# A change to a kernel

A Trainium2 kernel in Tile for eight cores. Each change is traced through the code before it is run; then its result is given, and at the end why.

## The inputs

From the reference program:

~~~python
kernel_name = 'mk_flamingo_gated_d1_seqx_r2_031799'
~~~

The reference program's inputs, by name, type and shape, before any split over the cores:

~~~text
x: bfloat16 [4, 1024, 512]
ctx_1024: bfloat16 [4, 1024, 512]
g_xattn: bfloat16 [1]
g_ffn: bfloat16 [1]
L0_xattn_Wq: bfloat16 [512, 512]
L0_xattn_bq: bfloat16 [512]
L0_xattn_Wk: bfloat16 [512, 512]
L0_xattn_bk: bfloat16 [512]
L0_xattn_Wv: bfloat16 [512, 512]
L0_xattn_bv: bfloat16 [512]
L0_xattn_Wo: bfloat16 [512, 512]
L0_xattn_bo: bfloat16 [512]
L0_ffn_router_w: bfloat16 [16, 512]
L0_ffn_router_b: bfloat16 [16]
L0_ffn_w1: bfloat16 [16, 512, 2048]
L0_ffn_b1: bfloat16 [16, 2048]
L0_ffn_w2: bfloat16 [16, 2048, 512]
L0_ffn_b2: bfloat16 [16, 512]
~~~

## The kernel

This version passes the check below. Parts that the changes do not touch are left out, as marked.

~~~python
import numpy as np
import ml_dtypes
from concourse.libnrt import PhysicalAddress
from concourse.replica_groups import get_dma_mask_from_physical, logical_to_physical_core_id
import concourse.bass as bass
from concourse import mybir
from concourse.kernels.custom_comms.mesh import tile_mesh_allgather_device, tile_mesh_alltoall_device
F32 = mybir.dt.float32
BF16 = mybir.dt.bfloat16
I32 = mybir.dt.int32
U32 = mybir.dt.uint32
ALU = mybir.AluOpType
ACT = mybir.ActivationFunctionType
AX = mybir.AxisListType
GROUPS = [list(range(8))]
P = 128
D = 512
NT = 4096
TPC = 512
TT = 4
E = 16
CAP = 640
NB = CAP // P
SA = 256
SB = CAP - SA
DFF = 2048
FC = DFF // P
SC = 32.0 ** -0.5
def input_shard_spec():
    return {
        "L0_ffn_w1": (("core_a", "core_b", "hbm"), None, None),
        "L0_ffn_b1": (("core_a", "core_b", "hbm"), None),
# ... lines 33 to 39 stand in the diff
    c[:, 128:256] = np.arange(128)[None, :]
# ... lines 41 to 47 stand in the diff
        for h in range(6):
            c[r * 6 + h, 420 + h] = 1.0
    tok = np.zeros((8 * 128, TT, 2), np.float32)
    for r in range(8):
        for t in range(TT):
            ids = (t // 2) * 2048 + r * 256 + (t % 2) * 128 + np.arange(128)
            tok[r * 128:(r + 1) * 128, t, 0] = ids // 16 * 16
            tok[r * 128:(r + 1) * 128, t, 1] = ids % 16
    msk = np.zeros((8, 2, 8, 128), np.float32)
# ... lines 57 to 59 left out
def kernel(tc, ins, outs):
# ... lines 61 to 67 left out
    pid = nc.partition_id()
    with tc.tile_pool(name="flg", bufs=1) as flg:
        fl = flg.tile([1, 1], I32, name="fl")
        with tc.manual_schedule():
            bad = fast_body(tc, nc, ins, x_d, ctx_d, out_d, pid, fl)
        with tc.If(bad > 0):
            safe_body(tc, nc, ins, x_d, ctx_d, out_d, pid)
def fast_body(tc, nc, ins, x_d, ctx_d, out_d, pid, fl):
    cc_np, tok_np, msk_np = const_tables()
    c_d = nc.inline_tensor(cc_np)
    b_d = nc.inline_tensor(np.concatenate([np.eye(128), np.triu(np.ones((128, 128)), 1)], 1).astype(ml_dtypes.bfloat16))
    tok_d = nc.inline_tensor(tok_np)
    msk_d = nc.inline_tensor(msk_np)
    V_, G_, S_, T_ = nc.vector, nc.gpsimd, nc.scalar, nc.tensor
    with (
        tc.tile_pool(name="cst", bufs=1) as cst,
        tc.tile_pool(name="wts", bufs=1) as wts,
        tc.tile_pool(name="act", bufs=1) as act,
        tc.tile_pool(name="wrk", bufs=2) as wrk,
        tc.tile_pool(name="drm", bufs=1, space=bass.MemoryType.DRAM) as drm,
    ):
        NYA, NYB = 4096, 6144
        x2m = drm.tile([2, 256, D], BF16, name="x2m")
        x2a = drm.tile([NT, D], BF16, name="x2a")
        ymA = drm.tile([2, SA, D], BF16, name="ymA")
        ymB = drm.tile([6, P, D], BF16, name="ymB")
        ya = drm.tile([NYA + NYB, D], BF16, name="ya")
        cntR = act.tile([16, E + 1], F32, name="cntR")
# ... lines 96 to 102 stand in the diff
            cm = tc.tile_pool(name=name, bufs=bufs, **kw)
            return cm, cm.__enter__()
        PS = dict(space=bass.MemoryType.PSUM, reuse_waits="tile")
        psS_cm, psS = pool("psS", 2, **PS)
        psA_cm, psA = pool("psA", 1, **PS)
        psM_cm, psM0 = pool("psM", 3, **PS)
        cur = {"m": psM0}
        def misc(shape, dt):
            return cur["m"].tile(shape, dt, name="mps")
        sem_i = [0]
        def send(dst, src, **kw):
            cc = cur["cc"]
            sem = cc.sems[sem_i[0]]
            sem_i[0] += 1
            inc = cc.remote_dma_broadcast_einops(dst, src, remote_sem=sem, **kw)
            cc.wait_inc(sem, inc, acquire=[dst])
        hp = pid % 2
        hc = hp * 256
        pair = (pid // 2) * 1024
        own, oth = pid * TPC, pair + 512 - hp * 512
        x_sb = st1.tile([P, 8, D], BF16, name="x_sb")
        cf = cst.tile([P, CW], F32, name="cf")
        ctxT = st1.tile([P, 4, 1024], BF16, name="ctxT")
        raw = {n: st1.tile([P, 2, D], BF16, name="raw" + n) for n in ("Wk", "Wq")}
        WT = {n: st1.tile([P, 4, 256], BF16, name="T_" + n) for n in ("Wk", "Wq", "Wv")}
        WT["Wo"] = act.tile([P, 4, D], BF16, name="T_Wo")
        cb = cst.tile([P, 2 * P], BF16, name="cb")
        def load_x(eng, blk):
            r0 = (own if blk % 2 else oth) + (blk // 2) * 256
            eng.dma_start(out=x_sb[:, 2 * blk:2 * blk + 2, :], in_=x_d[bass.ds(r0, 256), :].rearrange("(t p) d -> p t d", p=P))
        load_x(S_, 0)
        S_.dma_start(out=cb[:], in_=b_d[:, :])
        for n in ("Wk", "Wq"):
            S_.dma_start(out=raw[n][:, 0, :], in_=ins["L0_xattn_" + n][bass.ds(hc, P), :])
        for c in range(4):
            nc.sync.dma_start_transpose(out=ctxT[:, c, :], in_=ctx_d[bass.ds(pair, 1024), c * P:(c + 1) * P])
        for c in range(4):
            nc.sync.dma_start_transpose(out=WT["Wv"][:, c, :], in_=ins["L0_xattn_Wv"][bass.ds(hc, 256), c * P:(c + 1) * P])
        for n in ("Wk", "Wq"):
            nc.sync.dma_start(out=raw[n][:, 1, :], in_=ins["L0_xattn_" + n][bass.ds(hc + P, P), :])
        for c in range(4):
            nc.sync.dma_start_transpose(out=WT["Wo"][:, c, :], in_=ins["L0_xattn_Wo"][:, bass.ds((hc if c < 2 else 256 - hc) + (c % 2) * P, P)])
        load_x(nc.sync, 2)
        load_x(nc.sync, 3)
        nc.sync.dma_start(out=cf[:], in_=c_d[:, :])
        brows = cst.tile([36, P], BF16, name="brows")
        G_.dma_start(out=brows[0:2, :], in_=ins["L0_xattn_bq"][bass.ds(hc, 256)].rearrange("(a p) -> a p", p=P))
        G_.dma_start(out=brows[2:4, :], in_=ins["L0_xattn_bk"][bass.ds(hc, 256)].rearrange("(a p) -> a p", p=P))
        G_.dma_start(out=brows[4:36, :], in_=ins["L0_ffn_b1"].rearrange("e (a p) -> (e a) p", p=P))
        gg = cst.tile([P, 2], BF16, name="gg")
        G_.dma_start(out=gg[:, 0:1], in_=ins["g_xattn"].unsqueeze(0).to_broadcast([P, 1]))
        G_.dma_start(out=gg[:, 1:2], in_=ins["g_ffn"].unsqueeze(0).to_broadcast([P, 1]))
        bvb = cst.tile([P, 256], BF16, name="bvb")
        G_.dma_start(out=bvb[:], in_=ins["L0_xattn_bv"][bass.ds(hc, 256)].unsqueeze(0).to_broadcast([P, 256]))
        load_x(G_, 1)
        bob = cst.tile([P, D], BF16, name="bob")
        rbb = cst.tile([P, E], BF16, name="rbb")
        rw = cst.tile([E, D], BF16, name="rw")
        b2b = cst.tile([P, 2, D], BF16, name="b2b")
        tokf = cst.tile([P, TT, 2], F32, name="tokf")
        mskf = cst.tile([16, P], F32, name="mskf")
        w1s = wts.tile([P, 2, 4, DFF], BF16, name="w1s")
        w2s = wts.tile([P, 2, FC, D], BF16, name="w2s")
        ident = cb[:, 0:P]
        tri = cb[:, P:2 * P]
        identf = cf[:, 0:128]
        iota = cf[:, 128:256]
        ones = cst.tile([P, P], BF16, name="ones")
        V_.memset(ones[:], 1.0)
        ones_f = cst.tile([P, 1], F32, name="ones_f")
        V_.memset(ones_f[:], 1.0)
        eb = cst.tile([P, 2], F32, name="eb")
        V_.memset(eb[:], 2.718281828459045)
        mhalf = cst.tile([P, 2], F32, name="mhalf")
        V_.memset(mhalf[:], -0.5)
        tg = cst.tile([P, 2], F32, name="tg")
        bobt = st1.tile([P, D], F32, name="bobt")
        def tg_init():
            S_.activation(out=tg[:], in_=gg[:], func=ACT.Tanh)
            G_.tensor_scalar(out=bobt[:], in0=bob[:], scalar1=tg[:, 0:1], scalar2=None, op0=ALU.mult)
        def transpose_g(n, g, evac):
            ps = misc([P, 4, P], BF16)
            for c in range(4):
                T_.transpose(ps[:, c, :], raw[n][:, g, c * P:(c + 1) * P], ident)
            evac(out=WT[n][:, :, g * P:(g + 1) * P], in_=ps[:])
        bcol = cst.tile([P, 36], F32, name="bcol")
        rwT = cst.tile([P, 4, E], BF16, name="rwT")
        xnT = st1.tile([P, 4, 1024], BF16, name="xnT")
        xr = act.tile([P, TT, D], F32, name="xr")
        QT = st1.tile([P, 2, 1024], BF16, name="QT")
        KT = st1.tile([P, 2, 1024], BF16, name="KT")
        V = st1.tile([P, 8, 256], BF16, name="V")
        AT = act.tile([P, 2, TPC], BF16, name="AT")
        def ln1_stats(h):
            mv = wrk.tile([P, 2, 2], F32, name="mv")
            for i in range(2):
                st = wrk.tile([P, 6], F32, name="bnst", bufs=4)
                V_.bn_stats(out=st[:], in_=x_sb[:, 2 * h + i, :])
                V_.bn_aggr(out=mv[:, i, :], in_=st[:])
            ve = wrk.tile([P, 2], F32, name="ve")
            V_.tensor_scalar(out=ve[:], in0=mv[:, :, 1], scalar1=1e-5, scalar2=None, op0=ALU.add)
            rs = wrk.tile([P, 2], F32, name="rs")
            G_.tensor_tensor(out=rs[:], in0=ve[:], in1=mhalf[:], op=ALU.pow)
            return mv, rs
        def ln1_apply(h, mv, rs, i):
            t = 2 * h + i
            xn = st1.tile([P, D], BF16, name="xn", bufs=4)
            (G_ if h > 1 else V_).tensor_scalar(out=xn[:], in0=x_sb[:, t, :], scalar1=mv[:, i, 0:1], scalar2=rs[:, i:i + 1], op0=ALU.subtract, op1=ALU.mult)
            return xn
        def xn_transpose(t, xn, evac):
            ps = misc([P, 4, P], BF16)
            for c in range(4):
                T_.transpose(ps[:, c, :], xn[:, c * P:(c + 1) * P], ident)
            evac(out=xnT[:, :, t * P:(t + 1) * P], in_=ps[:])
        def k_proj(g, h, ps=None):
            ps = misc([P, 512], F32)
            for c in range(4):
                T_.matmul(ps[:], lhsT=WT["Wk"][:, c, g * P:(g + 1) * P], rhs=ctxT[:, c, h * 512:(h + 1) * 512], start=(c == 0), stop=(c == 3))
            V_.tensor_scalar(out=KT[:, g, h * 512:(h + 1) * 512], in0=ps[:], scalar1=bcol[:, 2 + g:3 + g], scalar2=None, op0=ALU.add)
        def q_proj(g, h):
            ps = misc([P, 256], F32)
            for c in range(4):
                T_.matmul(ps[:], lhsT=WT["Wq"][:, c, g * P:(g + 1) * P], rhs=xnT[:, c, h * 256:(h + 1) * 256], start=(c == 0), stop=(c == 3))
            V_.tensor_scalar(out=QT[:, g, h * 256:(h + 1) * 256], in0=ps[:], scalar1=bcol[:, g:g + 1], scalar2=None, op0=ALU.add)
        def v_proj(kt):
            ps = misc([P, 256], F32)
            for c in range(4):
                T_.matmul(ps[:], lhsT=ctxT[:, c, kt * P:(kt + 1) * P], rhs=WT["Wv"][:, c, :], start=(c == 0), stop=(c == 3))
# ... lines 231 to 233 left out
        wide = ones[:].unsqueeze(1).to_broadcast([P, 4, P])
        def keep_busy(n):
            ps = misc([P, 4, P], F32)
            for _ in range(n):
                T_.matmul(ps[:], lhsT=ones[:], rhs=wide, start=True, stop=True)
# ... lines 239 to 247 left out
        bps = misc([P, 36], BF16)
        T_.transpose(bps[:], brows[:], ident[0:36, 0:36])
        V_.tensor_copy(out=bcol[:], in_=bps[:])
        k_proj(0, 0)
        q_proj(0, 0)
        G_.dma_start(out=bob[:], in_=ins["L0_xattn_bo"].unsqueeze(0).to_broadcast([P, D]))
        G_.dma_start(out=rbb[:], in_=ins["L0_ffn_router_b"].unsqueeze(0).to_broadcast([P, E]))
        G_.dma_start(out=rw[:], in_=ins["L0_ffn_router_w"])
        G_.dma_start(out=b2b[:], in_=ins["L0_ffn_b2"].unsqueeze(0).to_broadcast([P, 2, D]))
        G_.dma_start(out=tokf[:].rearrange("p t v -> p (t v)"), in_=tok_d[bass.ds(pid * 128, 128), :])
        G_.dma_start(out=mskf[:], in_=msk_d[bass.ds(pid * 16, 16), :])
# ... lines 259 to 266 left out
        ext = act.tile([P, 2, 2, 256], F32, name="ext")
        def guard(h):
            lim = wrk.tile([P, 2], F32, name="lim")
            V_.tensor_reduce(out=lim[:], in_=ext[:, h], axis=AX.X, op=ALU.add)
            ok = wrk.tile([P, 1], F32, name="ok")
            V_.tensor_scalar(out=ok[:], in0=lim[:, 1:2], scalar1=1e25, scalar2=None, op0=ALU.is_le)
            V_.scalar_tensor_tensor(out=M[:, 2 * h:2 * h + 2, E], in0=lim[:, 0:1].to_broadcast([P, 2]), scalar=1e30, in1=ok[:].to_broadcast([P, 2]), op0=ALU.is_le, op1=ALU.mult)
# ... lines 274 to 282 stand in the diff
            V_.scalar_tensor_tensor(out=nb[:], in0=nt[:, 0, 0:E], scalar=float(CAP), in1=na[:], op0=ALU.min, op1=ALU.subtract)
# ... lines 284 to 290 stand in the diff
            return u // 16, (i % 2 if u < 16 else i // 2), (i // 2 if u < 16 else i % 2), u % 4
        def scores(u, j):
            h, qb, g, kp = unit(u)
            sp = psS.tile([P, 2, 2, 256], F32, name="sps")
            for k in range(2):
                kt = 2 * kp + k
                for i in range(2):
                    b = 32 * (2 * j + i)
                    T_.matmul(sp[:, i, k, :], lhsT=KT[b:b + 32, g, kt * P:(kt + 1) * P], rhs=QT[b:b + 32, g, (2 * h + qb) * 256:(2 * h + qb + 1) * 256],
                              start=(k == 0), stop=True, skip_group_check=(k == 1))
            pt = st1.tile([P, 2, 2, 256], BF16, name="pt", bufs=6)
            S_.activation(out=pt[:], in_=sp[:], func=ACT.Exp, scale=SC)
            pts.setdefault(u, []).append(pt)
        def avsm(u):
            h, qb, g, kp = unit(u)
            if kp == 0:
                acc[0] = psA.tile([P, 2, 256], F32, name="acc")
            a = acc[0]
            pt = pts.pop(u)
            for k in range(2):
                kt = 2 * kp + k
                for hd in range(4):
                    T_.matmul(a[32 * hd:32 * hd + 32, 0, :], lhsT=V[:, kt, (4 * g + hd) * 32:(4 * g + hd) * 32 + 32], rhs=pt[hd // 2][:, hd % 2, k, :],
                              start=(kt == 0), stop=(kt == 7), skip_group_check=True)
                for hd in range(4):
                    T_.matmul(a[32 * hd:32 * hd + 32, 1, :], lhsT=ones[:, 0:32], rhs=pt[hd // 2][:, hd % 2, k, :],
                              start=False, stop=(kt == 7), skip_group_check=True)
            if kp == 3:
                ac = st1.tile([P, 2, 256], F32, name="ac", bufs=2)
                V_.tensor_copy(out=ac[:], in_=a[:])
                def norm(ac=ac, g=g, h=h, i=(u // 4) % 4, dst=(AT[:, g, h * 256:(h + 1) * 256] if qb else AO[h][:, g, :])):
                    r = st1.tile([P, 256], F32, name="rsm", bufs=2)
                    V_.reciprocal(out=r[:], in_=ac[:, 1, :])
                    (V_ if i == 3 else G_).tensor_tensor(out=dst, in0=ac[:, 0, :], in1=r[:], op=ALU.mult)
                    for m, v in ((0, ac[:, 1, :]), (1, r[:])):
                        if i == 0:
                            G_.tensor_copy(out=ext[:, h, m, :], in_=v)
                        else:
                            (V_ if i == 3 else G_).tensor_tensor(out=ext[:, h, m, :], in0=ext[:, h, m, :], in1=v, op=ALU.add)
# ... lines 330 to 336 stand in the diff
        M = act.tile([P, TT, E + 1], BF16, name="M")
        Mc = act.tile([P, 3, E], BF16, name="Mc")
        x2fs = {}
        x2Ts = {}
        def o_proj(t):
            ps = misc([P, 512], F32)
            for g in range(4):
                src = AT[:, g, t * P:(t + 1) * P] if g < 2 else AR[t // 2][:, g - 2, (t % 2) * P:(t % 2 + 1) * P]
                T_.matmul(ps[:], lhsT=src, rhs=WT["Wo"][:, g, :], start=(g == 0), stop=(g == 3))
            V_.scalar_tensor_tensor(out=xr[:, t, :], in0=ps[:], scalar=tg[:, 0:1], in1=xr[:, t, :], op0=ALU.mult, op1=ALU.add)
            st = wrk.tile([P, 6], F32, name="bnst", bufs=4)
            V_.bn_stats(out=st[:], in_=xr[:, t, :])
            mv = wrk.tile([P, 2], F32, name="mv2")
            V_.bn_aggr(out=mv[:], in_=st[:])
            ve = wrk.tile([P, 1], F32, name="ve2")
            V_.tensor_scalar(out=ve[:], in0=mv[:, 1:2], scalar1=1e-5, scalar2=None, op0=ALU.add)
            rs = wrk.tile([P, 1], F32, name="rs2")
            G_.tensor_tensor(out=rs[:], in0=ve[:], in1=mhalf[:, 0:1], op=ALU.pow)
            return mv, rs
        def ln2_apply(t, mv, rs):
            x2f = wrk.tile([P, D], F32, name="x2f")
            V_.tensor_scalar(out=x2f[:], in0=xr[:, t, :], scalar1=mv[:, 0:1], scalar2=rs[:], op0=ALU.subtract, op1=ALU.mult)
            x2h = wrk.tile([P, 2, D], BF16, name="x2h")
            V_.tensor_copy(out=x2h[:, 0, :], in_=x2f[:])
            nc.sync.dma_start(out=x2m[t // 2, (t % 2) * P:(t % 2 + 1) * P, :], in_=x2h[:, 0, :])
            V_.tensor_tensor(out=x2h[:, 1, :], in0=x2f[:], in1=x2h[:, 0, :], op=ALU.subtract)
            x2fs[t] = x2h
        def x2_transpose(t):
            tp = misc([P, 8, P], BF16)
            for c in range(8):
                T_.transpose(tp[:, c, :], x2fs[t][:, c // 4, (c % 4) * P:(c % 4 + 1) * P], ident)
            x2T = wrk.tile([P, 8, P], BF16, name="x2T")
            V_.tensor_copy(out=x2T[:], in_=tp[:])
            x2Ts[t] = x2T
        def router(h):
            lp = misc([P, 2, E], F32)
            for i in range(2):
                for c in range(8):
                    T_.matmul(lp[:, i, :], lhsT=x2Ts[2 * h + i][:, c, :], rhs=rwT[:, c % 4, :], start=(i == 0 and c == 0), stop=(c == 7), skip_group_check=True)
            lg = wrk.tile([P, 2, E], F32, name="lg")
            V_.tensor_tensor(out=lg[:], in0=lp[:], in1=rbb[:].unsqueeze(1).to_broadcast([P, 2, E]), op=ALU.add)
            idxu = wrk.tile([P, 2, 8], U32, name="idxu")
# ... lines 379 to 382 left out
            V_.tensor_tensor(out=oh[:, hs], in0=iota[:, 0:E].unsqueeze(1).unsqueeze(1).to_broadcast([P, 2, 2, E]),
                             in1=idxf[:, hs, :].unsqueeze(3).to_broadcast([P, 2, 2, E]), op=ALU.is_equal)
            V_.tensor_tensor(out=M[:, hs, 0:E], in0=oh[:, hs, 0, :], in1=oh[:, hs, 1, :], op=ALU.add)
            if h == 0:
                G_.tensor_copy(out=Mc[:, 0, :], in_=M[:, 0, 0:E])
                G_.tensor_tensor(out=Mc[:, 1, :], in0=M[:, 0, 0:E], in1=M[:, 1, 0:E], op=ALU.add)
            else:
                G_.tensor_tensor(out=Mc[:, 2, :], in0=Mc[:, 1, :], in1=M[:, 2, 0:E], op=ALU.add)
        def x2_send(h):
            send(x2a[h * 2048:(h + 1) * 2048, :].flatten(), x2m[h].flatten(), repeat="R c -> S (R c)")
        def counts(h):
            cps = misc([1, E + 1], F32)
            for i in range(2):
                T_.matmul(cps[:], lhsT=ones[:, 0:1], rhs=M[:, 2 * h + i, :], start=(i == 0), stop=(i == 1))
            cnt = wrk.tile([1, E + 1], F32, name="cnt")
            V_.tensor_copy(out=cnt[:], in_=cps[:])
            send(cntR[8 * h:8 * h + 8, :], cnt[:], repeat="R p c -> S (R p) c")
        aA = act.tile([P, TT, 2], F32, name="aA")
        isA = act.tile([P, TT, 2], F32, name="isA")
        tmpA = act.tile([P, TT, 2, E], F32, name="tmpA")
        def pos_a():
            pp = misc([P, 2, E], F32)
# ... lines 405 to 415 left out
            hi = wrk.tile([P, 2, 2], F32, name="hia")
# ... lines 417 to 419 left out
        def table_oh(hi, lo, nt, nh):
# ... lines 421 to 428 left out
            for v in range(2):
                h = wrk.tile([P, 4, 2, 48], BF16, name=f"ohv{v}", bufs=1)
                (G_ if v else V_).tensor_tensor(out=h[:, 0:nt, :, 0:rows], in0=ohx[:, 0:2 * nt, 0:rows].rearrange("p (t k) r -> p t k r", k=2),
                                                in1=tokf[:, 0:nt, v:v + 1].unsqueeze(3).to_broadcast([P, nt, 2, rows]), op=ALU.mult)
                hv.append(h)
            return hv, ohl
        def table(hv, ohl, nt, nh):
            rows = 8 * nh
            Tp = misc([rows, P], F32)
            for t in range(nt):
                for k in range(2):
                    for v in range(2):
                        T_.matmul(Tp[:], lhsT=hv[v][:, t, k, 0:rows], rhs=ohl[:, 2 * t + k, :], start=(t == 0 and k == 0 and v == 0), stop=(t == nt - 1 and k == 1 and v == 1))
            Ts = wrk.tile([48, P], F32, name="Ts")
            V_.tensor_copy(out=Ts[0:rows], in_=Tp[:])
            Ta = Tas[0 if nh == 4 else 1]
            send(Ta[0:rows], Ts[0:rows], rearrange="R (S h) l -> S (R h) l")
            return Ta
        def gather_idx(Ta, nh, col):
            rows = 8 * nh
            ip = misc([P, nh], F32)
            T_.matmul(ip[:], lhsT=Ta[0:rows, :], rhs=cf[0:rows, col:col + nh], start=True, stop=True)
            idg = wrk.tile([P, 6], I32, name="idg")
            V_.tensor_scalar(out=idg[:, 0:nh], in0=ip[:], scalar1=float(NT - 1), scalar2=None, op0=ALU.min)
            return idg
        def gather_x(idg, nh, src):
            xgs = []
            for b in range(nh):
                xg = wrk.tile([P, D], BF16, name="xg", bufs=6)
                G_.indirect_dma_start(out=xg[:], out_offset=None, in_=src, in_offset=bass.IndirectOffsetOnAxis(ap=idg[:, b:b + 1], axis=0))
                xgs.append(xg)
            return xgs
        def x_block(xg, XT, b, nb, evac):
            ps = misc([P, 4, P], BF16)
            for c in range(4):
                T_.transpose(ps[:, c, :], xg[:, c * P:(c + 1) * P], ident)
            evac(out=XT[:, b // nb, :, (b % nb) * P:(b % nb + 1) * P], in_=ps[:])
        def rw_prep():
            rps = misc([P, 4, E], BF16)
            for c in range(4):
                T_.transpose(rps[:, c, :], rw[:, c * P:(c + 1) * P], ident[0:E, 0:E])
            V_.tensor_copy(out=rwT[:], in_=rps[:])
        def xr_init(t):
            G_.tensor_tensor(out=xr[:, t, :], in0=bobt[:], in1=x_sb[:, 4 * (t // 2) + 2 + t % 2, :], op=ALU.add)
        fill = {u: [] for u in range(-1, 40)}
        def at(u, f, *a):
            fill[u].append((f, a))
        lnb = {}
        def lnb_stats(blk):
            lnb[blk] = ln1_stats(blk)
        def lnb_a(blk, i):
            lnb[blk, i] = ln1_apply(blk, *lnb[blk], i)
        def lnb_x(blk, i):
            xn_transpose(2 * blk + i, lnb[blk, i], vcopy)
        def xchg(h):
            cc = cur["cc"]
            sem = cc.sems[sem_i[0]]
            sem_i[0] += 1
            for arm in tc.SwitchCoreId([mybir.EngineType.Pool], n=256):
                rank = arm.logical % 8
                me, peer = [logical_to_physical_core_id(arm.logical - rank + r, arm.node_id_4) for r in (rank, rank ^ 1)]
                to = PhysicalAddress.from_phys(peer, node_id=arm.node_id_4)
                mask = get_dma_mask_from_physical(me, peer)
# ... lines 492 to 498 stand in the diff
        at(1, tg_init)
        for i in range(2):
            at(1, lnb_x, 1, i)
        at(2, q_proj, 0, 1)
        at(5, transpose_g, "Wk", 1, vcopy)
        at(5, transpose_g, "Wq", 1, vcopy)
        at(6, k_proj, 1, 0)
# ... lines 506 to 510 left out
        for blk in (2, 3):
            for i in range(2):
                at(3 * blk + 2 + i, lnb_a, blk, i)
                at((11 if blk == 2 else 15) + i, lnb_x, blk, i)
# ... lines 515 to 519 left out
        at(14, open_cc)
        at(14, xchg, 0)
        at(20, q_proj, 0, 3)
        at(24, q_proj, 1, 3)
        at(28, xchg, 1)
        st = {}
        def ochain(t):
            st["ln", t] = o_proj(t)
# ... lines 528 to 542 stand in the diff
            st["Ta"] = table(*st["hla"], 2, 4)
        def s_idxa():
            st["idg"] = gather_idx(st["Ta"], 4, 416)
        def s_gath():
            st["xgA"] = gather_x(st["idg"], 4, x2a[0:2048, :])
        at(26, s_posa)
        at(28, s_taba)
        at(31, s_idxa)
# ... lines 551 to 557 left out
        for u in range(32):
            for f, a in fill[u]:
# ... lines 560 to 568 left out
        avsm(31)
        for cm in (psM_cm, psA_cm, psS_cm, st1_cm):
            cm.__exit__(None, None, None)
        psH_cm, psH = pool("psH", 3, **PS)
        psY_cm, psY = pool("psY", 2, **PS)
        psO_cm, cur["m"] = pool("psO", 3, **PS)
        st2_cm = tc.tile_pool(name="st2", bufs=1, reuse_waits="tile")
        st2 = st2_cm.__enter__()
# ... lines 577 to 583 stand in the diff
            hp = psH.tile([P, 512], F32, name="hp")
            for c in range(4):
                T_.matmul(hp[:, 0:n], lhsT=w1s[:, e, c, f * P:(f + 1) * P], rhs=XT[:, e, c, :], start=(c == 0), stop=(c == 3))
            S_.activation(out=hTs[e][:, f, 0:n], in_=hp[:, 0:n], func=ACT.Gelu, bias=bcol[:, 4 + e * FC + f:5 + e * FC + f])
        def mm2(e, s, dst):
            yp = psY.tile([P, 512], F32, name="yp")
            for f in range(FC):
                T_.matmul(yp[:], lhsT=hTs[e][:, f, s * P:(s + 1) * P], rhs=w2s[:, e, f, :], start=(f == 0), stop=(f == FC - 1))
            yb = wrk.tile([P, D], BF16, name="yb")
            V_.tensor_tensor(out=yb[:], in0=yp[:], in1=b2b[:, e, :], op=ALU.add)
            nc.sync.dma_start(out=dst, in_=yb[:])
# ... lines 595 to 601 left out
        lchain(2)
        lchain(3)
        for f in range(0, 5):
            mm1(0, f, XTA, SA)
        x2_transpose(2)
        mm1(0, 5, XTA, SA)
        mm1(0, 6, XTA, SA)
        x2_transpose(3)
        for f in range(7, 10):
            mm1(0, f, XTA, SA)
        guard(1)
        router(1)
        for f in range(10, 14):
            mm1(0, f, XTA, SA)
        counts(1)
        x2_send(1)
        for f in range(14, 16):
# ... lines 619 to 645 stand in the diff
            V_.tensor_scalar(out=isA[:, 0:2, :], in0=aA[:, 0:2, :], scalar1=float(SA), scalar2=None, op0=ALU.is_lt)
            inB = sm4("inB")
            V_.scalar_tensor_tensor(out=inB[:], in0=b[:], scalar=float(SB), in1=kept[:], op0=ALU.is_lt, op1=ALU.mult)
            V_.tensor_tensor(out=inB[:], in0=inB[:], in1=isA[:], op=ALU.is_gt)
            g1 = sm4("g1b")
            V_.tensor_scalar(out=g1[:], in0=b[:], scalar1=128.0, scalar2=None, op0=ALU.is_ge)
            blk = sm4("blk")
            V_.scalar_tensor_tensor(out=blk[:], in0=b[:], scalar=256.0, in1=g1[:], op0=ALU.is_ge, op1=ALU.add)
            lo = sm4("lob")
            V_.scalar_tensor_tensor(out=lo[:], in0=blk[:], scalar=-128.0, in1=b[:], op0=ALU.mult, op1=ALU.add)
            hi = sm4("hib")
            V_.scalar_tensor_tensor(out=hi[:], in0=idxf[:], scalar=3.0, in1=blk[:], op0=ALU.mult, op1=ALU.add)
            dr = sm4("dr")
            V_.tensor_scalar(out=dr[:], in0=inB[:], scalar1=-1000.0, scalar2=1000.0, op0=ALU.mult, op1=ALU.add)
            V_.tensor_tensor(out=hi[:], in0=hi[:], in1=dr[:], op=ALU.add)
            st["b"] = (b, blk, kept, inB)
            return hi, lo
        def rows_and_gates():
            b, blk, kept, inB = st["b"]
            tb = act.tile([P, TT, 2, E], F32, name="tmpB")
            rA, rB = sm4("rA"), sm4("rB")
            V_.tensor_tensor(out=tb[:], in0=oh[:], in1=cf[:, 384:400].unsqueeze(1).unsqueeze(1).to_broadcast([P, TT, 2, E]), op=ALU.mult)
            V_.tensor_reduce(out=rA[:], in_=tb[:], axis=AX.X, op=ALU.add)
            V_.tensor_tensor(out=rA[:], in0=rA[:], in1=aA[:], op=ALU.add)
            keptA = sm4("keptA")
            V_.tensor_tensor(out=keptA[:], in0=isA[:], in1=kept[:], op=ALU.mult)
            V_.tensor_tensor(out=rA[:], in0=rA[:], in1=keptA[:], op=ALU.mult)
# ... lines 673 to 679 stand in the diff
            V_.tensor_tensor(out=dv[:], in0=vals[:, :, 1], in1=vals[:, :, 0], op=ALU.subtract)
            ev = act.tile([P, TT], F32, name="ev")
            for i in range(2):
                G_.tensor_tensor(out=ev[:, 2 * i:2 * i + 2], in0=eb[:], in1=dv[:, 2 * i:2 * i + 2], op=ALU.pow)
            gt = sm4("gt")
            den = act.tile([P, TT], F32, name="den")
            V_.tensor_scalar(out=den[:], in0=ev[:], scalar1=1.0, scalar2=None, op0=ALU.add)
            V_.reciprocal(out=gt[:, :, 0], in_=den[:])
            V_.tensor_tensor(out=gt[:, :, 1], in0=gt[:, :, 0], in1=ev[:], op=ALU.mult)
            gk = sm4("gk")
            V_.tensor_tensor(out=gk[:], in0=gt[:], in1=kept[:], op=ALU.mult)
            dn2 = act.tile([P, TT], F32, name="dn2")
            V_.tensor_reduce(out=dn2[:], in_=gk[:], axis=AX.X, op=ALU.add)
# ... lines 693 to 695 left out
            V_.tensor_tensor(out=gw[:], in0=gk[:], in1=rd2[:].unsqueeze(2).to_broadcast([P, TT, 2]), op=ALU.mult)
            V_.tensor_scalar(out=gw[:], in0=gw[:], scalar1=tg[:, 1:2], scalar2=None, op0=ALU.mult)
        ohb = table_oh(*pos_b(), 4, 6)
        for f in range(5, 15):
            mm1(1, f, XTA, SA)
        TaB = table(*ohb, 4, 6)
        mm1(1, 15, XTA, SA)
        mm2(0, 0, ymA[0, 0:P, :])
        idB = gather_idx(TaB, 6, 420)
        xgB = gather_x(idB, 6, x2a[:, :])
        mm2(0, 1, ymA[0, P:2 * P, :])
        send(ya[0:2048, :].flatten(), ymA[0].flatten(), repeat="R c -> S (R c)")
        for b in range(6):
            x_block(xgB[b], XTB, b, 3, vcopy)
            if b == 2:
                mm2(1, 0, ymA[1, 0:P, :])
        mm2(1, 1, ymA[1, P:2 * P, :])
        send(ya[2048:4096, :].flatten(), ymA[1].flatten(), repeat="R c -> S (R c)")
        rows_and_gates()
        flag()
        for e in range(2):
            for f in range(16):
# ... lines 718 to 757 stand in the diff
def safe_tables():
    c = np.zeros((128, 410), np.float32)
    c[:, 0:128] = np.arange(128)[None, :]
    c[:, 128:256] = np.triu(np.ones((128, 128)), 1)
    c[:, 256:384] = np.eye(128)
    for h in range(10):
        for r in range(8):
            c[r * 10 + h, 384 + h] = 1.0
    c[:, 394:410] = np.arange(16)[None, :] * CAP
    tok = np.zeros((8 * 128, TT), np.float32)
    for r in range(8):
        for t in range(TT):
            tok[r * 128:(r + 1) * 128, t] = r * TPC + t * 128 + np.arange(128)
    msk = np.zeros((8 * 8, 128), np.float32)
# ... lines 772 to 774 left out
def safe_body(tc, nc, ins, x_d, ctx_d, out_d, pid):
# ... lines 776 to 779 left out
    with (
        tc.tile_pool(name="cst", bufs=1) as cst,
        tc.tile_pool(name="wts", bufs=1) as wts,
        tc.tile_pool(name="act", bufs=1) as act,
        tc.tile_pool(name="wrk", bufs=3) as wrk,
        tc.tile_pool(name="sml", bufs=4) as sml,
        tc.tile_pool(name="psS", bufs=2, space=bass.MemoryType.PSUM) as psS,
        tc.tile_pool(name="psA", bufs=1, space=bass.MemoryType.PSUM) as psA,
        tc.tile_pool(name="psM", bufs=2, space=bass.MemoryType.PSUM) as psM,
        tc.tile_pool(name="drm", bufs=1, space=bass.MemoryType.DRAM) as drm,
    ):
        st1_cm = tc.tile_pool(name="st1", bufs=1)
        st1 = st1_cm.__enter__()
        cw = {}
        x_sb = st1.tile([P, TT, D], BF16, name="x_sb")
        nc.sync.dma_start(out=x_sb[:], in_=x_d[bass.ds(pid * TPC, TPC), :].rearrange("(t p) d -> p t d", p=P))
        ctx_sb = st1.tile([P, 8, D], BF16, name="ctx_sb")
        nc.scalar.dma_start(out=ctx_sb[:], in_=ctx_d[bass.ds((pid // 2) * 1024, 1024), :].rearrange("(t p) d -> p t d", p=P))
        cf = cst.tile([P, 410], F32, name="cf")
        nc.sync.dma_start(out=cf[:], in_=c_d[:, :])
        for n in ("Wk", "Wq", "Wv", "Wo"):
            w = st1.tile([P, 4, D], BF16, name="raw_" + n)
            nc.sync.dma_start(out=w[:], in_=ins["L0_xattn_" + n].rearrange("(t p) d -> p t d", p=P))
            cw[n] = w
        tokf = cst.tile([P, TT], F32, name="tokf")
        nc.sync.dma_start(out=tokf[:], in_=tok_d[bass.ds(pid * 128, 128), :])
        mskf = cst.tile([8, P], F32, name="mskf")
        nc.sync.dma_start(out=mskf[:], in_=msk_d[bass.ds(pid * 8, 8), :])
        brows = cst.tile([40, P], BF16, name="brows")
# ... lines 809 to 811 left out
        bvb = cst.tile([P, D], BF16, name="bvb")
        nc.scalar.dma_start(out=bvb[:], in_=ins["L0_xattn_bv"].unsqueeze(0).to_broadcast([P, D]))
        bob = cst.tile([P, D], BF16, name="bob")
        nc.scalar.dma_start(out=bob[:], in_=ins["L0_xattn_bo"].unsqueeze(0).to_broadcast([P, D]))
        rbb = cst.tile([P, E], BF16, name="rbb")
        nc.scalar.dma_start(out=rbb[:], in_=ins["L0_ffn_router_b"].unsqueeze(0).to_broadcast([P, E]))
        rw = cst.tile([E, D], BF16, name="rw")
        nc.scalar.dma_start(out=rw[:], in_=ins["L0_ffn_router_w"])
        b2b = cst.tile([P, 2, D], BF16, name="b2b")
        nc.scalar.dma_start(out=b2b[:], in_=ins["L0_ffn_b2"].unsqueeze(0).to_broadcast([P, 2, D]))
# ... lines 822 to 835 left out
        identf = cf[:, 256:384]
# ... lines 837 to 840 left out
        ones_f = cst.tile([P, P], F32, name="ones_f")
# ... lines 842 to 891 left out
        AT = act.tile([P, 4, TPC], BF16, name="AT")
# ... lines 893 to 911 left out
        for t in range(TT):
            at = st1.tile([P, D], BF16, name="at", bufs=2)
            for hd in range(16):
# ... lines 915 to 918 left out
                mx = sml.tile([P, 1], F32, name="smx")
# ... lines 920 to 922 left out
                pt = wrk.tile([P, 8, P], BF16, name="pt")
# ... lines 924 to 941 left out
        st2_cm = tc.tile_pool(name="st2", bufs=1, reuse_waits="tile")
        st2 = st2_cm.__enter__()
        xr = act.tile([P, TT, D], F32, name="xr")
# ... lines 945 to 949 left out
        x2a = drm.tile([NT, D], BF16, name="x2a")
# ... lines 951 to 982 left out
        oh = act.tile([P, TT, 2, E], F32, name="oh")
# ... lines 984 to 994 left out
        pos = act.tile([P, TT, 2], F32, name="pos")
        pre = act.tile([P, TT, E], F32, name="pre")
        for t in range(TT):
            pp = psM.tile([P, E], F32, name="mps")
# ... lines 999 to 1015 left out
        gw = act.tile([P, TT, 2], F32, name="gw")
# ... lines 1017 to 1051 left out
        ya = drm.tile([8 * 2 * CAP, D], BF16, name="ya")
# ... lines 1053 to 1078 left out
        for t in range(TT):
            ys = []
            for k in range(2):
                yg = st2.tile([P, D], BF16, name="yg", bufs=4)
                nc.gpsimd.indirect_dma_start(out=yg[:], out_offset=None, in_=ya[:, :], in_offset=bass.IndirectOffsetOnAxis(ap=sli[:, t, k:k + 1], axis=0))
                ys.append(yg)
            a1 = st2.tile([P, D], F32, name="a1", bufs=2)
            nc.vector.scalar_tensor_tensor(out=a1[:], in0=ys[0][:], scalar=gw[:, t, 0:1], in1=xr[:, t, :], op0=ALU.mult, op1=ALU.add)
            ob = st2.tile([P, D], BF16, name="ob", bufs=2)
# ... lines 1088 to 1093 left out
~~~

## The check

Each version is built for the chip and then run in the instruction-level simulator with its race detector on. The run must end, and the outputs must be finite and agree with the reference within bounds. A version can fail by a data race, a semaphore race, a deadlock, NaN or inf, wrong values, a read of memory that it has not written, or a refusal by the build. The simulator fills memory that was never written with NaN and refuses most reads of bytes that still belong to an earlier tile. Tile gives a tile its slot at its first write; tiles of one tag take their slots in the order in which the code first writes them, while other ready work may be reordered; a deadlock over slots is found when the kernel is built. The race detector takes semaphore waits and drains, with what follows from them, as order. Queue order serves between TensorE's matmuls and transposes, except in the row-tile case below; on another engine it does not order a compute instruction's write after an earlier compute instruction's read, whatever the distance. It also counts as data races, when nothing orders them, two engines on one PSUM bank and 32-partition quadrant, reads included; two matmuls from different row tiles of one tiling mode into one bank and quadrant; and two Pool instructions in which different Q7 cores both read or both write the same 16 partitions, the cores being counted from each operand's start partition. A wait on an engine's compute instruction covers its earlier compute instructions. Most reads of SBUF or PSUM bytes last written under another tensor's name are refused, padding included.

## Change 1, to the kernel above

~~~diff
--- before.py
+++ after.py
@@ -33,7 +33,7 @@
         "L0_ffn_w2": (("core_a", "core_b", "hbm"), None, None),
         "L0_ffn_b2": (("core_a", "core_b", "hbm"), None),
     }
-CW = 128 * 3 + 16 * 2 + 4 + 6
+CW = 128 * 3 + 16 * 2 + 4 + 6 + 8
 def const_tables():
     c = np.zeros((128, CW), np.float32)
     c[:, 0:128] = np.eye(128)
@@ -41,7 +41,10 @@
     c[:, 256:384] = np.triu(np.ones((128, 128)), 1)
     e = np.arange(16)
     c[:, 384:400] = ((e % 2) * 2048 + (e // 2) * 256)[None, :]
-    c[:, 400:416] = (4096 + (e % 2) * 3072 + (e // 2) * 128)[None, :]
+    c[:, 400:416] = (4096 + (e % 2) * 1024 + (e // 2) * 128)[None, :]
+    for i in range(16):
+        for j in range(8):
+            c[i, 426 + j] = float(i % 8 < j)
     for r in range(8):
         for h in range(4):
             c[r * 4 + h, 416 + h] = 1.0
@@ -96,7 +99,8 @@
         Tas = [act.tile([48, P], F32, name=f"Ta{h}") for h in range(2)]
         AR = [act.tile([P, 2, 256], BF16, name=f"AR{h}") for h in range(2)]
         AO = [act.tile([P, 2, 256], BF16, name=f"AO{h}") for h in range(2)]
-        shared = [AR[0][:], AR[1][:], x2a[:], ya[:], cntR[:], Tas[0][:], Tas[1][:]]
+        land = act.tile([P, TT, 8, D], BF16, name="land")
+        shared = [land[:], AR[0][:], AR[1][:], x2a[:], ya[:], cntR[:], Tas[0][:], Tas[1][:]]
         st1_cm = tc.tile_pool(name="st1", bufs=1)
         st1 = st1_cm.__enter__()
         def pool(name, bufs, **kw):
@@ -274,9 +278,13 @@
         def flag():
             fp = misc([1, 2, E + 1], F32)
             T_.matmul(fp[:, 0, :], lhsT=ones_f[0:16, :], rhs=cntR[:], start=True, stop=False, skip_group_check=True)
-            T_.matmul(fp[:, 1, :], lhsT=ones_f[0:8, :], rhs=cntR[0:8, :], start=False, stop=True, skip_group_check=True)
+            T_.matmul(fp[:, 1, 0:E], lhsT=ones_f[0:8, :], rhs=kA[:], start=False, stop=True, skip_group_check=True)
             nt = wrk.tile([1, 2, E + 1], F32, name="nt")
-            V_.tensor_copy(out=nt[:], in_=fp[:])
+            V_.tensor_copy(out=nt[:, 0, :], in_=fp[:, 0, :])
+            V_.tensor_copy(out=nt[:, 1, 0:E], in_=fp[:, 1, 0:E])
+            mk = wrk.tile([1, 1], F32, name="mk")
+            V_.tensor_reduce(out=mk[:], in_=nt[:, 1, 0:E], axis=AX.X, op=ALU.max)
+            V_.tensor_scalar(out=mk[:], in0=mk[:], scalar1=float(2 * SA), scalar2=None, op0=ALU.is_gt)
             na = wrk.tile([1, E], F32, name="na")
             V_.tensor_scalar(out=na[:], in0=nt[:, 1, 0:E], scalar1=float(SA), scalar2=None, op0=ALU.min)
             nb = wrk.tile([1, E], F32, name="nb")
@@ -284,7 +292,7 @@
             mx = wrk.tile([1, 1], F32, name="mx")
             V_.tensor_reduce(out=mx[:], in_=nb[:], axis=AX.X, op=ALU.max)
             b1 = wrk.tile([1, 1], F32, name="b1")
-            V_.tensor_scalar(out=b1[:], in0=mx[:], scalar1=float(SB), scalar2=None, op0=ALU.is_gt)
+            V_.tensor_scalar(out=b1[:], in0=mx[:], scalar1=float(SB), scalar2=mk[:], op0=ALU.is_gt, op1=ALU.max)
             V_.scalar_tensor_tensor(out=fl[:], in0=nt[:, 0, E:E + 1], scalar=4095.5, in1=b1[:], op0=ALU.is_lt, op1=ALU.max)
         def unit(u):
             i = (u // 4) % 4
@@ -330,7 +338,7 @@
                 if u % 16 == 15:
                     norm()
                 else:
-                    fill[{19: 23, 23: 27, 27: 29}.get(u, u + 2)].append((norm, ()))
+                    fill[{19: 24, 23: 27, 27: 29}.get(u, u + 2)].append((norm, ()))
         idxf = act.tile([P, TT, 2], F32, name="idxf")
         vals = act.tile([P, TT, 8], F32, name="vals")
         oh = act.tile([P, TT, 2, E], F32, name="oh")
@@ -492,7 +500,7 @@
                 cc.remote_dma(AR[h][:], AO[h][:], remote_sem=sem, pid=to.pnc, routing_id=to.rid, dma_engine_mask=mask)
                 cc.wait_inc(sem, get_dma_mask_from_physical(peer, me).bit_count(), acquire=[AR[h][:]])
         def open_cc():
-            cur["cm"] = tc.collective(replica_groups=GROUPS, shared_outs=shared, sems=16)
+            cur["cm"] = tc.collective(replica_groups=GROUPS, shared_outs=shared, sems=20)
             cur["cc"] = cur["cm"].__enter__()
         for i in range(8):
             at(1 + i // 2, v_proj, i)
@@ -528,15 +536,15 @@
         def lchain(t):
             ln2_apply(t, *st["ln", t])
         at(18, ochain, 0)
+        at(19, lchain, 0)
         at(19, ochain, 1)
-        at(19, lchain, 0)
         at(20, lchain, 1)
-        at(20, x2_transpose, 0)
-        at(21, x2_transpose, 1)
-        at(21, guard, 0)
-        at(22, router, 0)
-        at(23, counts, 0)
-        at(23, x2_send, 0)
+        at(21, x2_transpose, 0)
+        at(22, x2_transpose, 1)
+        at(22, guard, 0)
+        at(23, router, 0)
+        at(24, counts, 0)
+        at(24, x2_send, 0)
         def s_posa():
             st["hla"] = table_oh(*pos_a(), 2, 4)
         def s_taba():
@@ -577,7 +585,6 @@
         XTA = act.tile([P, 2, 4, SA], BF16, name="XTA")
         XTB = st2.tile([P, 2, 4, SB], BF16, name="XTB")
         hTs = {}
-        land = st2.tile([P, TT, 8, D], BF16, name="land")
         def mm1(e, f, XT, n):
             if f == 0:
                 hTs[e] = st2.tile([P, FC, SB], BF16, name="hT", bufs=2)
@@ -619,27 +626,38 @@
             mm1(0, f, XTA, SA)
         for f in range(0, 5):
             mm1(1, f, XTA, SA)
+        kA = act.tile([8, E], F32, name="kA")
+        ones_w = cst.tile([8, P], F32, name="ones_w")
+        V_.memset(ones_w[:], 1.0)
         rowi = act.tile([P, TT, 2], I32, name="rowi")
         gw = act.tile([P, TT, 2], F32, name="gw")
         def sm4(name):
             return act.tile([P, TT, 2], F32, name=name)
         def pos_b():
-            pp = misc([P, 5, E], F32)
+            cp = misc([8, E], F32)
+            T_.matmul(cp[:], lhsT=cf[0:16, 426:434], rhs=cntR[:, 0:E], start=True, stop=True)
+            V_.tensor_scalar(out=kA[:], in0=cp[:], scalar1=-1.0, scalar2=float(CAP), op0=ALU.mult, op1=ALU.add)
+            V_.tensor_tensor(out=kA[:], in0=kA[:], in1=cntR[0:8, 0:E], op=ALU.min)
+            V_.tensor_scalar(out=kA[:], in0=kA[:], scalar1=0.0, scalar2=None, op0=ALU.max)
+            pp = misc([P, 6, E], F32)
             T_.matmul(pp[:, 0:4, :], lhsT=tri, rhs=M[:, :, 0:E], start=True, stop=False, skip_group_check=True)
             T_.matmul(pp[:, 1:4, :], lhsT=ones[:], rhs=Mc[:], start=False, stop=False, skip_group_check=True)
             T_.matmul(pp[:, 4, :], lhsT=ones[:], rhs=Mc[:, 1, :], start=False, stop=False, skip_group_check=True)
             T_.matmul(pp[:, 4, :], lhsT=mskf[0:8, :], rhs=cntR[0:8, 0:E], start=False, stop=True, skip_group_check=True)
             T_.matmul(pp[:, 0:4, :], lhsT=mskf[:], rhs=cntR[:, 0:E].unsqueeze(1).to_broadcast([16, 4, E]), start=False, stop=True, skip_group_check=True)
+            T_.matmul(pp[:, 5, :], lhsT=ones_w[:], rhs=kA[:], start=False, stop=True, skip_group_check=True)
+            po = act.tile([P, E], F32, name="po")
+            V_.tensor_scalar(out=po[:], in0=pp[:, 5, :], scalar1=float(-SA), scalar2=0.0, op0=ALU.add, op1=ALU.max)
+            V_.tensor_tensor(out=po[:], in0=pp[:, 4, :], in1=po[:], op=ALU.subtract)
             tmp = act.tile([P, TT, 2, E], F32, name="tmpB")
             V_.tensor_tensor(out=tmp[:], in0=oh[:], in1=pp[:, 0:4, :].unsqueeze(2).to_broadcast([P, TT, 2, E]), op=ALU.mult)
             pos = sm4("pos")
             V_.tensor_reduce(out=pos[:], in_=tmp[:], axis=AX.X, op=ALU.add)
-            V_.tensor_tensor(out=tmpA[:, 2:4], in0=oh[:, 2:4], in1=pp[:, 4:5, :].unsqueeze(2).to_broadcast([P, 2, 2, E]), op=ALU.mult)
+            V_.tensor_tensor(out=tmpA[:, 2:4], in0=oh[:, 2:4], in1=po[:].unsqueeze(1).unsqueeze(1).to_broadcast([P, 2, 2, E]), op=ALU.mult)
             V_.tensor_reduce(out=aA[:, 2:4, :], in_=tmpA[:, 2:4], axis=AX.X, op=ALU.add)
-            am = sm4("am")
-            V_.tensor_scalar(out=am[:], in0=aA[:], scalar1=float(SA), scalar2=None, op0=ALU.min)
             b = sm4("bslot")
-            V_.tensor_tensor(out=b[:], in0=pos[:], in1=am[:], op=ALU.subtract)
+            V_.tensor_scalar(out=b[:, 0:2], in0=aA[:, 0:2], scalar1=float(-SA), scalar2=None, op0=ALU.add)
+            V_.tensor_tensor(out=b[:, 2:4], in0=pos[:, 2:4], in1=aA[:, 2:4], op=ALU.subtract)
             kept = sm4("kept")
             V_.tensor_scalar(out=kept[:], in0=pos[:], scalar1=float(CAP), scalar2=None, op0=ALU.is_lt)
             V_.memset(isA[:, 2:4, :], 0.0)
@@ -673,7 +691,7 @@
             V_.tensor_tensor(out=tb[:], in0=oh[:], in1=cf[:, 400:416].unsqueeze(1).unsqueeze(1).to_broadcast([P, TT, 2, E]), op=ALU.mult)
             V_.tensor_reduce(out=rB[:], in_=tb[:], axis=AX.X, op=ALU.add)
             V_.tensor_tensor(out=rB[:], in0=rB[:], in1=b[:], op=ALU.add)
-            V_.scalar_tensor_tensor(out=rB[:], in0=blk[:], scalar=896.0, in1=rB[:], op0=ALU.mult, op1=ALU.add)
+            V_.scalar_tensor_tensor(out=rB[:], in0=blk[:], scalar=1920.0, in1=rB[:], op0=ALU.mult, op1=ALU.add)
             V_.tensor_tensor(out=rB[:], in0=rB[:], in1=inB[:], op=ALU.mult)
             V_.tensor_tensor(out=rowi[:], in0=rA[:], in1=rB[:], op=ALU.add)
             dv = act.tile([P, TT], F32, name="dv")
@@ -718,40 +736,58 @@
                 mm1(e, f, XTB, SB)
         bad = nc.values_load(fl[0:1, 0:1], min_val=0, max_val=1)
         V_.memset(land[:], 0.0)
-        for i in range(6):
-            mm2(i // 3, i % 3, ymB[i])
+        def yb_send(i):
             send(ya[NYA + i * 1024:NYA + (i + 1) * 1024, :].flatten(), ymB[i].flatten(), repeat="R c -> S (R c)")
-        cur["cm"].__exit__(None, None, None)
-        ygs = []
-        with tc.collective(replica_groups=GROUPS, shared_outs=[land[:]], sems=4, stream="o") as co:
-            for t in range(TT):
-                for k in range(2):
-                    yg = st2.tile([P, D], BF16, name="yg", bufs=8)
-                    G_.indirect_dma_start(out=yg[:], out_offset=None, in_=ya[:, :], in_offset=bass.IndirectOffsetOnAxis(ap=rowi[:, t, k:k + 1], axis=0))
-                    ygs.append(yg)
-            obs = []
-            for t in range(TT):
-                a1 = wrk.tile([P, D], F32, name="a1")
-                V_.scalar_tensor_tensor(out=a1[:], in0=ygs[2 * t][:], scalar=gw[:, t, 0:1], in1=xr[:, t, :], op0=ALU.mult, op1=ALU.add)
-                ob = wrk.tile([P, D], BF16, name="ob", bufs=4)
-                V_.scalar_tensor_tensor(out=ob[:], in0=ygs[2 * t + 1][:], scalar=gw[:, t, 1:2], in1=a1[:], op0=ALU.mult, op1=ALU.add)
-                obs.append(ob)
+        ygs, obs = {}, {}
+        def y_gather(t, hi):
+            for k in range(2):
+                yg = st2.tile([P, D], BF16, name="yg", bufs=8)
+                G_.indirect_dma_start(out=yg[:], out_offset=None, in_=ya[0:hi, :], in_offset=bass.IndirectOffsetOnAxis(ap=rowi[:, t, k:k + 1], axis=0))
+                ygs[t, k] = yg
+        def combine(t):
+            a1 = wrk.tile([P, D], F32, name="a1")
+            V_.scalar_tensor_tensor(out=a1[:], in0=ygs[t, 0][:], scalar=gw[:, t, 0:1], in1=xr[:, t, :], op0=ALU.mult, op1=ALU.add)
+            ob = wrk.tile([P, D], BF16, name="ob", bufs=4)
+            V_.scalar_tensor_tensor(out=ob[:], in0=ygs[t, 1][:], scalar=gw[:, t, 1:2], in1=a1[:], op0=ALU.mult, op1=ALU.add)
+            obs[t] = ob
+        def to_zero(ts):
+            cc = cur["cc"]
+            sems = [cc.sems[sem_i[0] + i] for i in range(len(ts))]
+            sem_i[0] += len(ts)
             for arm in tc.SwitchCoreId([mybir.EngineType.Pool], n=256):
                 rank = arm.logical % 8
                 phys = [logical_to_physical_core_id(arm.logical - rank + r, arm.node_id_4) for r in range(8)]
                 masks = [get_dma_mask_from_physical(phys[r], phys[0]) for r in range(8)]
                 if rank:
                     to = PhysicalAddress.from_phys(phys[0], node_id=arm.node_id_4)
-                    for t in range(TT):
-                        co.remote_dma(land[:, t, rank, :], obs[t][:], remote_sem=co.sems[t], pid=to.pnc, routing_id=to.rid, dma_engine_mask=masks[rank])
+                    for t, sem in zip(ts, sems):
+                        cc.remote_dma(land[:, t, rank, :], obs[t][:], remote_sem=sem, pid=to.pnc, routing_id=to.rid, dma_engine_mask=masks[rank])
                 else:
-                    co.wait_entry_barrier(synchronizes=[land[:]])
-                    for t in range(TT):
-                        co.wait_inc(co.sems[t], sum(m.bit_count() for m in masks[1:]), acquire=[land[:, t]])
+                    cc.wait_entry_barrier(synchronizes=[land[:]])
+                    for t, sem in zip(ts, sems):
+                        cc.wait_inc(sem, sum(m.bit_count() for m in masks[1:]), acquire=[land[:, t]])
         ov = out_d.rearrange("(r t p) d -> t p r d", r=8, t=TT)
-        for t in range(TT):
+        def write_out(t):
             nc.sync.dma_start(out=ov[t, :, 0, :], in_=obs[t][:])
             (S_ if t % 2 else nc.sync).dma_start(out=ov[t, :, 1:8, :], in_=land[:, t, 1:8, :])
+        for i in range(5):
+            mm2(i % 2, i // 2, ymB[i])
+            yb_send(i)
+        y_gather(0, NYA + 4096)
+        y_gather(1, NYA + 4096)
+        mm2(1, 2, ymB[5])
+        combine(0)
+        combine(1)
+        yb_send(5)
+        to_zero((0, 1))
+        y_gather(2, NYA + NYB)
+        y_gather(3, NYA + NYB)
+        combine(2)
+        combine(3)
+        to_zero((2, 3))
+        cur["cm"].__exit__(None, None, None)
+        for t in range(TT):
+            write_out(t)
         for cm in (st2_cm, psO_cm, psY_cm, psH_cm):
             cm.__exit__(None, None, None)
         return bad
~~~

### Trace

1. Hunks in order.
   - `CW` grows by 8 columns to 434. `cf[0:16, 426:434]` holds `i % 8 < j`. The B row base stride becomes 1024.
   - `land` leaves `st2` for `act` and joins `shared`.
   - `flag` reads `kA` and adds `mk`.
   - The `norm` for u=19 moves from fill 23 to 24. `sems` goes from 16 to 20.
   - The first-half chain shifts by one fill slot.
   - `pos_b` gains `cp`, `kA`, `pp[:, 5]` and `po`.
   - The `blk` factor becomes 1920.
   - The tail runs `mm2` block-major, gathers with a bound, and sends to core 0 in two pairs inside the first collective. The second collective "o" goes.

2. B rows. `b` is 128*blk+lo, so the row is 4096 + (e%2)*1024 + (e//2)*128 + blk*2048 + lo. `mm2(i % 2, i // 2, ymB[i])` sends to `NYA + i*1024`, with i = 2*blk + e%2 and 128 rows per rank. For i=0 that is 4096, for i=3 it is 7168, and for i=5 it is 9216 to 10240 = NYA+NYB. The layouts agree.

3. Can a gather with `hi = NYA + 4096` go past 8192? For t=0,1, `b = aA - 256`. Block 2 needs b >= 256, so more than 512 first-half tokens on one expert. The first half has 4096 assignments over 16 experts, about 256 each. `mk` flags counts above 512. In the ordinary case the bound holds, and dropped rows become 0.

4. Slots of the second half. `cp[j]` sums the counts of all ranks below j over both halves. `kA = max(min(640 - cp, cntR), 0)` is the kept first-half count per rank, and `ones_w` sums it to all partitions. `b = pos - pp4 + max(KA - 256, 0)` places second-half tokens after the first half's overflow. Slots stay unique, so the values close.

5. PSUM and operands. `pp` is [P, 6, 16] fp32, 384 bytes, one bank. The first matmul has `start=True` and clears the bank's bits, so the first write to columns of `pp[:, 5]` overwrites, as the Trainium skill states for `first_mm`. `po` reads one PSUM input beside SBUF. In `flag`, column E of row 1 is unwritten, and the two separate copies skip it. `mk` is a [1,1] fp32 pointer scalar on partition 0. All are legal.

6. Names. `kA` and `ones_w` are bound before `pos_b()` and `flag()` are called. `kA` is written by three Vector instructions before either matmul reads it. `nt[:, 1, 0:E]` and `nt[:, 0, :]` are written before their reads.

7. Fill shift. `ac` has 2 slots, written for u=19, 23 and 27. The norm of 19 at 24 precedes the write for 27. The norm of 23 stays at 27, so `ext[:, 1]` still starts with the i=0 copy. `router` at 23 precedes `counts` at 24, and `s_posa` stays at 26. `x2h` has 2 slots, with transposes at 21 and 22. Nothing here locks.

8. Semaphores. Two `xchg`, two `x2_send`, two `counts`, two `table`, two ymA sends and six ymB sends make 16. `to_zero` takes 2+2, so 20, one per use. A second `wait_entry_barrier` is issued on core 0; its definition is not printed.

9. Is the memset of `land` on core 0 ordered before remote writes into it, now that the entry barrier is far earlier? On core 0, `V_.memset(land[:], 0.0)` precedes the Vector add producing `yb`, which leads to the `ymB` store and the send. Another rank's `combine(0)` needs `ya[0:8192]`, which includes core 0's sends 0 to 4. Its `to_zero` follows that. The wait on the later Vector instruction covers the memset. Ordered.

10. Does core 0 waiting in `to_zero((0, 1))` stall the others? Its `yb_send(5)` is issued earlier in the Pool code, and the other ranks need only that. No cycle. The last sends write `ya[9216:10240]` while the early gathers read below 8192, so they are disjoint.

11. Space. `land` is 4*8*512*2 = 32768 bytes per partition. It moves from `st2`, which opens after `st1` closes, into `act`, which stays open with `st1`. Bytes per partition:
    - `cst`: about 8760.
    - `wts`: 32768 + 32768 = 65536.
    - `act` without `land`: T_Wo 4096, AR+AO 4096, Ta 1024, xr 8192, AT 2048, ext 4096, XTA 4096, the rest about 3000; about 30650.
    - `st1`: x_sb 8192, ctxT 8192, raw 4096, WT 6144, bobt 2048, xnT 8192, QT+KT+V 12288, xn 4096, pt 12288, ac 4096, rsm 2048; 71680.
    - `wrk`, the larger printed tags: x2f, x2h, x2T, a1 and ob 4096 each, xg 6144, yb 2048, Ts 1024, ohv 1536; about 31230.

12. Those sum to about 207900 without `land`. The Trainium skill's SBUF page puts usable space at about 208 KiB, 212992 bytes, so the passing version nearly fills it. With `land` in `act` the sum is about 240600, over by some 27 KiB and above even the 229376 physical bytes.

13. Could the late first write save it? The memset comes after `st1` closes. The `st2` phase then holds XTB 6144, hT 24576 and yg 8192, 38912 in all, and 240600 - 71680 + 38912 is about 207900, which fits. That needs `land` to have no address while `st1` lives. But `shared` is handed to `tc.collective` in `open_cc` at fill 14, with `st1` full, and `act` was opened below `st1`. Leaving out XTA, a1, ob and yb as not yet written, the fill-14 to 31 peak with `land` is still about 226000. How the builder reserves a pool is not printed, so the refusal is probable, not certain.

14. Weighing. Indexing, order, semaphores and PSUM use close on printed lines. The fault that stands is 32 KiB moved beside a 70 KiB stage in an already full SBUF. The forecast is a refusal by the build for lack of space. If slots were placed wholly late, the riskiest access would be the remote write into `land` after its memset, which the send chain of step 9 closes.

Verdict before the run: the build refuses it (chance of passing: 38 in 100).

### Result

The version was refused by the build.

~~~text
ValueError: Not enough space for pool "st1" with 70 kb per partition, max_allocated=0 in MemoryType.SB. There was 37.75 kb per partition left
Pool allocated at kernel.py:118
~~~

## Trying a fix

Steps 11 to 13 found it: "st1" needs step 11's 70 kb and 37.75 are left. `land` takes 32; removing it leaves 69.75, so `ones_w` (512 bytes) must go too. With `land` in `st2`, `to_zero` needs a collective opened after `st1` closes; `ones_w` borrows a `Ts` slot.

~~~diff
--- before.py
+++ after.py
@@ -100,6 +100,5 @@
         AR = [act.tile([P, 2, 256], BF16, name=f"AR{h}") for h in range(2)]
         AO = [act.tile([P, 2, 256], BF16, name=f"AO{h}") for h in range(2)]
-        land = act.tile([P, TT, 8, D], BF16, name="land")
-        shared = [land[:], AR[0][:], AR[1][:], x2a[:], ya[:], cntR[:], Tas[0][:], Tas[1][:]]
+        shared = [AR[0][:], AR[1][:], x2a[:], ya[:], cntR[:], Tas[0][:], Tas[1][:]]
         st1_cm = tc.tile_pool(name="st1", bufs=1)
         st1 = st1_cm.__enter__()
@@ -501,5 +500,5 @@
                 cc.wait_inc(sem, get_dma_mask_from_physical(peer, me).bit_count(), acquire=[AR[h][:]])
         def open_cc():
-            cur["cm"] = tc.collective(replica_groups=GROUPS, shared_outs=shared, sems=20)
+            cur["cm"] = tc.collective(replica_groups=GROUPS, shared_outs=shared, sems=16)
             cur["cc"] = cur["cm"].__enter__()
         for i in range(8):
@@ -585,4 +584,5 @@
         XTA = act.tile([P, 2, 4, SA], BF16, name="XTA")
         XTB = st2.tile([P, 2, 4, SB], BF16, name="XTB")
+        land = st2.tile([P, TT, 8, D], BF16, name="land")
         hTs = {}
         def mm1(e, f, XT, n):
@@ -628,5 +628,5 @@
             mm1(1, f, XTA, SA)
         kA = act.tile([8, E], F32, name="kA")
-        ones_w = cst.tile([8, P], F32, name="ones_w")
+        ones_w = wrk.tile([8, P], F32, name="Ts")
         V_.memset(ones_w[:], 1.0)
         rowi = act.tile([P, TT, 2], I32, name="rowi")
@@ -764,5 +764,6 @@
                         cc.remote_dma(land[:, t, rank, :], obs[t][:], remote_sem=sem, pid=to.pnc, routing_id=to.rid, dma_engine_mask=masks[rank])
                 else:
-                    cc.wait_entry_barrier(synchronizes=[land[:]])
+                    if ts[0] == 0:
+                        cc.wait_entry_barrier(synchronizes=[land[:]])
                     for t, sem in zip(ts, sems):
                         cc.wait_inc(sem, sum(m.bit_count() for m in masks[1:]), acquire=[land[:, t]])
@@ -780,11 +781,14 @@
         combine(1)
         yb_send(5)
-        to_zero((0, 1))
-        y_gather(2, NYA + NYB)
-        y_gather(3, NYA + NYB)
-        combine(2)
-        combine(3)
-        to_zero((2, 3))
         cur["cm"].__exit__(None, None, None)
+        with tc.collective(replica_groups=GROUPS, shared_outs=[land[:]], sems=4, stream="o") as co:
+            cur["cc"] = co
+            sem_i[0] = 0
+            to_zero((0, 1))
+            y_gather(2, NYA + NYB)
+            y_gather(3, NYA + NYB)
+            combine(2)
+            combine(3)
+            to_zero((2, 3))
         for t in range(TT):
             write_out(t)
~~~

About 37.75 + 32 + 0.5 = 70.25 kb remain for the 70 kb of `st1`; `st2` with `land` also counts 70 kb from printed tiles. Collective semaphores stay 16 and 4, one per use. The third `Ts` write reuses the slot of the first table, long sent. Thin margin, a rounded message, or a hidden race in the new slot arithmetic or early gathers remain the risks. Chance of passing: 74 in 100.

The patched version passed the check.

The run confirms that the patched version builds and passes; it was not run on a chip. The patch cures the space fault but gives up the sends to core 0 inside the first collective: "o" is back, with both pairs in it. "so `ones_w` (512 bytes) must go too" is too strong, since any 0.25 kb freed would close the sum. No run tested either space saving or the guarded `wait_entry_barrier` alone.

## Why change 1 failed

The deciding rule is read from the message: pools open together must fit together at full size, however late a tile in one of them is first written. Before the change `land` lay in `st2`, which opens only after `st1` is closed, so the two used the same space in turn. `act` stays open beside `st1`, so the 32 KiB of `land` came on top.

On a chip. The build refuses this version, so no program exists and nothing reaches a chip.

The trace in hindsight. The forecast was right. Steps 11 and 12 decided it. Step 12 is false in "over by some 27 KiB": the message gives 70 − 37.75 = 32.25 KiB. The gap of about 5.3 KiB is probably tiles outside its sum, some of them in lines left out. Step 13 left open how the builder reserves a pool; the message settles it, since its 37.75 kb left agrees with the open pools at full size, XTA, `a1`, `ob` and `yb` included. Its "which fits" for the `st2` phase is false too: `st2` at 38912 bytes is 38 KiB, and the message leaves 37.75. Step 9 is false in "core 0's sends 0 to 4": send 4 writes `ya[8192:9216]`, above the rows that the early gathers read, so only sends 0 to 3 are meant; its order still follows from those. Step 1 is too broad in "The first-half chain shifts by one fill slot": `ochain` and `lchain` keep their slots, with only their order at 19 changed, and the shift begins at `x2_transpose`. The doubt in step 8 was about a second `wait_entry_barrier`: the patched version issues it only for the first pair. No second fault showed.

To carry over. When a change moves a tile from a late-opened pool into one open beside an earlier large pool, add up every pool open at that point at full size, small new tiles included, however late the tile is first written.
